# A change to a kernel

A Trainium2 kernel in raw Bass. Each change is traced through the code before it is run; then its result is given, and at the end why.

## The inputs

From the reference program:

~~~python
kernel_name = 'mk_gnn_preln_d4_gnn_r64_111ab1'
~~~

The reference program's inputs, by name, type and shape:

~~~text
x: float32 [100000, 64]
src: int32 [50000]
dst: int32 [50000]
edge_type_16: int32 [50000]
L0_gnn_weight: float32 [16, 64, 64]
L1_gnn_Wl: float32 [3, 64, 64]
L1_gnn_Wr: float32 [3, 64, 64]
L1_gnn_b: float32 [3, 64]
L2_gnn_weight1: float32 [64, 64]
L2_gnn_weight2: float32 [64, 64]
L3_gnn_Wl1: float32 [128, 64]
L3_gnn_bl1: float32 [128]
L3_gnn_Wr1: float32 [128, 64]
L3_gnn_br1: float32 [128]
L3_gnn_att1: float32 [4, 32]
L3_gnn_bias1: float32 [128]
L3_gnn_Wl2: float32 [64, 128]
L3_gnn_bl2: float32 [64]
L3_gnn_Wr2: float32 [64, 128]
L3_gnn_br2: float32 [64]
L3_gnn_att2: float32 [1, 64]
L3_gnn_bias2: float32 [64]
~~~

## The kernel

This version passes the check below. Parts that the changes do not touch are left out, as marked.

~~~python
from contextlib import ExitStack
import numpy as np
import concourse.bass as bass
from concourse import mybir
ALU = mybir.AluOpType
ACT = mybir.ActivationFunctionType
F32 = mybir.dt.float32
F16 = mybir.dt.float16
I32 = mybir.dt.int32
AX_X = mybir.AxisListType.X
P = 128
N = 100000
# ... lines 13 to 21 left out
GROUPS = C // G4
# ... lines 23 to 57 left out
def build_program(nc, x, src, dst, etype, w0, wl, wr, wb, w1, w2, gwl1, gbl1, gwr1, gbr1, gatt1, gbias1,
                  gwl2, gbl2, gwr2, gbr2, gatt2, gbias2, out):
    with ExitStack() as ctx:
# ... lines 61 to 94 left out
        G = sb("G", [P, 2, C * D])
        XB = sb("XB", [P, 2, C * D])
        HH = sb("HH", [P, 2, C * D2])
        R = sb("R", [P, 2, C * D2])
        O = sb("O", [P, 2, C * D2])
        PG = sb("PG", [P, 2, PC * D])
        AT = sb("AT", [P, 2, 512])
        SX = sb("SX", [P, 2, 1024])
        XC = sb("XC", [P, C * D])
# ... lines 104 to 178 left out
        s_turned, s_copied = sem("groups_transposed"), sem("transposed_copied")
# ... lines 180 to 183 left out
        s_scan = sem("chunk_scanned")
        s_patch, s_patched = sem("patch_rows_gathered"), sem("patch_rows_scattered")
        s_prep, s_lone = sem("prep_step"), sem("lone_xl2_stored")
        s_exp, s_elu = sem("exponentials_made"), sem("elu_made")
# ... lines 188 to 211 left out
        ALL = GROUPS * CHUNKS
        def edge_units(v):
            made = [("step0", v), ("back2", v - 3)], [("step1", v - 1), ("sum", v - 1), ("back1", v - 2)], [("step2", v - 2), ("back0", v - 1)]
            return [[(stage, u) for stage, u in part if 0 <= u < ALL] for part in made]
        EDGE_UNITS = [unit for v in range(ALL + 3) for part in edge_units(v) for unit in part]
# ... lines 217 to 248 left out
        IN_LAYERS = Nodes([t[0:NP_, 0:NW] for t in upper] + [spare[0:NP_, j * NW:(j + 1) * NW] for j in range(3)],
                          [SX[0:NP_, j, :] for j in range(2)],
# ... lines 251 to 253 left out
        IN_ATT2 = Nodes([flat[0][0:NP_, j * NW:(j + 1) * NW] for j in range(7)],
# ... lines 255 to 257 left out
                        [[SX[:, k, 0:NW4] for k in range(2)], [SX[:, k, 512:512 + NW4] for k in range(2)],
# ... lines 259 to 264 left out
        def node_units(v, first=EARLY_GROUPS, end=NGROUPS):
            made = [("turn", v), ("step0", v - 1), ("step1", v - 2), ("step2", v - 3), ("back", v - 4)]
            return [(stage, first + w) for stage, w in made if 0 <= w < end - first]
# ... lines 268 to 285 left out
        FEATS_AT_ONCE = 8
# ... lines 287 to 293 left out
        HOT_P = [SX[:].bitcast(F16)[:, b, 0:HOT_COLS * P].rearrange("p (j n) -> p j n", n=P) for b in range(2)]
# ... lines 295 to 297 left out
        MASKED = [SX[:].rearrange("p b n -> p (b n)"), EE[:, 6:, :].rearrange("p k t -> p (k t)")[:, 0:2048]]
        counts, before = {}, {}
# ... lines 300 to 305 left out
        for k, layer in enumerate(LAYERS):
            normed = k >= 2
            plan(layer, ld=TURNS * 16, res=normed * TURNS * 16, st=(1 + normed) * TURNS * 16, tot=TURNS * 16, gath=TURNS * 16 * G4,
                 scan=CHUNKS, ready=GROUPS * CHUNKS + 1, group=GROUPS * CHUNKS + 1, done=(CHUNKS + 2) * normed, ln=normed, carry=1,
                 patch=(2 + normed) * 16, patched=(1 + normed) * 16)
        plan("att1", ld=TURNS * 16, st=TURNS * 16, gath=TURNS * 16 * G4, ready=CHUNKS, group=GROUPS * CHUNKS, patch=16)
        plan("sum1", ld=TURNS * 16, st=TURNS * 16, scan=C * CHUNKS, ready=2 * ALL + 1, group=GROUPS * CHUNKS + 1, carry=1,
             patch=16, patched=32)
        plan("att2", ld=TURNS * 16, done=CHUNKS, patch=16)
        plan("sum2", ld=2 * TURNS * 16, st=TURNS * 16, ready=ALL, carry=1, patch=32, patched=16)
# ... lines 316 to 319 left out
        for name in ("att1", "soft1", "sum1", "sum1 patch", "att2", "soft2", "sum2", "sum2 patch"):
# ... lines 321 to 323 left out
        SUM_LAG = 2
# ... lines 325 to 329 left out
        ELU = [AT[:, 0, :], AT[:, 1, :], XC[:, 0:512], XC[:, 512:1024]]
        TURNED_IN = (0, 1, 4, 5)
# ... lines 332 to 353 left out
        def _(sp):
# ... lines 355 to 432 left out
            def products_out(phase):
                def wait(i, b):
                    sp.wait_ge(s_out, before[phase, "group"] + AHEAD + GROUPS * (i + 1))
# ... lines 436 to 454 left out
            def layer_program(k, layer):
# ... lines 456 to 467 left out
                def body(i, b, last_it, first=False, more=True):
# ... lines 469 to 473 left out
                    if more:
                        sp.wait_ge(s_copied, before[layer, "group"] + GROUPS * (i + 1))
                        right_in(i + 2, b)
                    if not normed:
                        sp.wait_ge(s_out, before[layer, "group"] + AHEAD + GROUPS * (i + 1))
# ... lines 479 to 538 left out
            def sums(i, it, b, more=True):
                sp.wait_ge(s_scan, before["sum1", "scan"] + C * (i + 1))
# ... lines 541 to 543 left out
                products_out("sum1")(i, b)
# ... lines 545 to 547 left out
            for b in range(2):
                sums(CHUNKS - 2 + b, TURNS - 1, b, more=False)
                sp.wait_ge(s_rows[b], 32 * (TURNS + 1))
                sp.wait_ge(s_st[b], before["sum1", "st"] + 16 * TURNS)
            barrier()
            patched("sum1", 2)
# ... lines 554 to 599 left out
        def _(pool):
# ... lines 601 to 644 left out
                    settle()
                    with pool.Fori(0, TURNS) as it:
                        for b in range(2):
                            step.reset()
                            w = 2 * it + b
                            step(pool.tensor_copy(w_record, record[:, bass.ds(w * (4 * C), 4 * C)]))
                            step(pool.tensor_copy(w_place, places[:, bass.ds(w * C, C)]))
                            for j in range(C):
                                pool.indirect_dma_start(sort_rows, bass.IndirectOffsetOnAxis(ap=w_place[:, j:j + 1], axis=0),
                                                        w_record[:, 4 * j:4 * j + 4], None, bounds_check=ROWS - 1,
                                                        oob_is_err=False).then_inc(s_place[b], 16)
                            pool.wait_ge(s_place[b], bit * (TURNS * 16 * C) + it * (16 * C) + 16 * C)
                            settle()
                    pool.dma_start(record, sort_rows.rearrange("(p t) k -> p (t k)", t=TILES)).then_inc(s_move, 16)
                    moved_in_pass(3)
                    pool.drain().then_inc(s_moved, 1)
                step.reset()
            pool.wait_ge(s_order, 1)
            def keep_rows(turn):
                b, to = turn % 2, (xsrc, xdst)[turn // PCHUNKS]
                pool.wait_ge(s_pg[b], 16 * PC * (turn // 2 + 1))
                pool.dma_start(chunk(to, turn % PCHUNKS, PC * D), PG[:, b, :]).then_inc(s_pst[b], 16)
            for turn in range(2 * PCHUNKS):
                b, idx = turn % 2, (srci, dsti)[turn // PCHUNKS]
                if turn >= 2:
                    pool.wait_ge(*kept_rows(turn - 2))
                for j in range(PC):
                    at = turn % PCHUNKS * PC + j
                    gather(PG[:, b, j * D:(j + 1) * D], x, idx[:, at:at + 1], N - 1, s_pg[b])
                    if j == PC // 2 and turn and turn - 1 not in SP_KEEPS:
                        keep_rows(turn - 1)
            keep_rows(2 * PCHUNKS - 1)
            for b in range(2):
                pool.wait_ge(*kept_rows(2 * PCHUNKS - 2 + b))
            pool.wait_ge(s_info, 16)
            def after(phase):
                pool.wait_ge(bar, 4 * BAR[phase])
            def scatter(of, table_, idx, bound, signal):
                return pool.indirect_dma_start(table_, bass.IndirectOffsetOnAxis(ap=idx, axis=0), of, None,
                                               bounds_check=bound, oob_is_err=False).then_inc(signal, 16)
            at_tail, to_tail, last_tail = colsi[:, IX_FTG:IX_FTG + 1], colsi[:, IX_FT:IX_FT + 1], colsi[:, IX_LAST:IX_LAST + 1]
            to_tail4, last_tail4 = colsi[:, IX_FT4:IX_FT4 + 1], colsi[:, IX_LAST4:IX_LAST4 + 1]
            pool.iota(EE[:, 3, :].bitcast(I32), pattern=[[1, TILES]], base=0, channel_multiplier=TILES).then_inc(s_rows_id, 1)
            gather(PG[:, 0, 0:2], node_info, colsi[:, IX_LASTQ:IX_LASTQ + 1], P * LOB * HI - 1, s_patch)
            for t in range(TILES):
                if t == TILES - 48:
                    after("prep")
                    gather(XB[:, 0, 0:D], by_row(resid[0]), at_tail, ROWS - 1, s_first)
                if t == TILES - 24:
                    pool.wait_ge(s_fnorm, 1)
                    scatter(O[:, 0, 0:D], states[0], to_tail, ROWS - 1, s_fput)
                    scatter(XB[:, 0, 0:D], by_row(resid[0]), to_tail, ROWS - 1, s_fput)
                gather(INFO[:, t, :], node_info, srcq[:, t:t + 1], P * LOB * HI - 1, s_infog if t < INFO_LEFT else s_info_left)
            pool.wait_ge(s_fput, 32)
            def gathers(phase, table_, idx, free):
                for i in range(CHUNKS):
                    b = i % 2
                    if i >= 2:
                        free(i, i // 2, b)
                    at = (i if phase in LAYERS else CHUNKS - 1 - i) * C
                    for j in range(C):
                        gather(G[:, b, j * D:(j + 1) * D], table_, idx[:, at + j:at + j + 1], table_.shape[0] - 1, s_g[b][j // G4])
            for k, layer in enumerate(LAYERS):
                normed = k >= 2
                after(layer)
                gathers(layer, states[k][0:2 * ROWS, :], srcq, lambda i, it, b: pool.wait_ge(s_scan, before[layer, "scan"] - 1 + i))
                after(layer + " patch")
                gather(R[:, 0, 0:D], by_row(total[k + 1]), at_tail, ROWS - 1, s_patch)
                gather(HH[:, 0, D:D2], states[k][0:2 * ROWS, :], at_tail, ROWS - 1, s_patch)
                if normed:
                    gather(XB[:, 0, 0:D], by_row(resid[k - 2]), at_tail, ROWS - 1, s_patch)
                    pool.wait_ge(s_done, before[layer, "done"] + CHUNKS + 2)
                else:
                    pool.wait_ge(s_out, before[layer, "group"] + AHEAD + GROUPS * CHUNKS + 1)
                if k < 3:
                    scatter(O[:, 0, 0:D], states[k + 1], to_tail, ROWS - 1, s_patched)
                else:
                    scatter(O[:, 0, 0:D], states[3], to_tail4, 3 * ROWS - 1, s_patched)
                if normed:
                    scatter(XB[:, 0, 0:D], by_row(resid[k - 1]), to_tail, ROWS - 1, s_patched)
# ... lines 725 to 730 stand in the diff
            scatter(O[:, 0, 0:D], states_l2, to_tail, ROWS - 1, s_patched)
            scatter(O[:, 0, C * D:C * D + D], by_row(table_r2), to_tail, ROWS - 1, s_patched)
            after("att2")
            gather(VB[:], by_row(table_r2), last_tail, ROWS - 1, s_patch)
            for i in range(CHUNKS):
                if i >= 4:
                    pool.wait_ge(s_kept_near[i % 4], 16 * (i // 4))
                at = (CHUNKS - 1 - i) * C
                for j in range(C):
                    gather(NEAR[i % 4][:, j * D:(j + 1) * D], states_l2, dsti[:, at + j:at + j + 1], ROWS, s_near[i % 4])
            after("sum2")
            for i in range(CHUNKS):
                b = i % 2
                for j in range(C):
                    if j % G4 == 0:
                        pool.wait_ge(s_ready, before["sum2", "ready"] + GROUPS * i + j // G4 + 1)
                    scatter(O[:, b, j * D:(j + 1) * D], out, dstq[:, i * C + j:i * C + j + 1], N - 1, s_sc[b])
            after("sum2 patch")
            gather(R[:, 0, 0:D], by_row(total_g2), at_tail, ROWS - 1, s_patch)
            gather(XB[:, 0, 0:D], by_row(resid[2]), at_tail, ROWS - 1, s_patch)
            pool.wait_ge(s_sm, SM_STEPS)
            scatter(O[:, 0, 0:D], out, colsi[:, IX_OUT:IX_OUT + 1], N - 1, s_patched)
            pool.wait_ge(s_patched, counts["patched"])
        @block.vector
        def _(dve):
            step = Chain(dve, chv)
            barrier = Barrier(dve)
            cast, tt, ts = dve.tensor_copy, dve.tensor_tensor, dve.tensor_scalar
            def col(k):
                return cols[:, k:k + 1]
            def coli(k):
                return colsi[:, k:k + 1]
            step(dve.memset(zeroh[:], 0.0))
            step(dve.memset(ones[:], 1.0))
            step(dve.memset(epsc[:], EPS))
            step(dve.memset(onec[:], 1.0))
            dve.wait_ge(s_const, 5)
            step(cast(iota_h[:], XC[:, 0:HI + 1].bitcast(I32)))
            step(cast(relc[:], XC[:, 0:RELS // 2].bitcast(I32)))
            step(ts(relc[0:D], relc[0:D], 2.0, None, ALU.mult))
            step(ts(relc[D:P], relc[D:P], 2.0, 1.0, ALU.mult, ALU.add))
            dve.wait_ge(s_dst, 16 * 3)
            step(cast(number, dsti[:]))
            step(dve.memset(few[:], -1.0))
            step(tt(one[:, 1:], number[:, 0:TILES - 1], number[:, 1:], ALU.is_gt))
            step(dve.memset(one[:, 0:1], 0.0))
            dve.tensor_reduce(few[:, 0:1], one, AX_X, ALU.max).then_inc(s_ends, 1)
            dve.wait_ge(s_met, 1)
            ends, out_of_order = all_sums[0:1, :], masked[0:1, :]
            step(cast(ends, PS[0:1, 7, 0:P]))
            step(dve.memset(out_of_order, 0.0))
            step(tt(out_of_order[:, 1:], ends[:, 0:P - 1], PS[0:1, 7, P + 1:2 * P], ALU.is_gt))
            step(tt(out_of_order, out_of_order, PS[0:1, 7, 2 * P:3 * P], ALU.max))
            step(dve.tensor_reduce(few[0:1, 2:3], out_of_order, AX_X, ALU.max))
            cast(few[0:1, 3:4].bitcast(I32), few[0:1, 2:3]).then_inc(s_asked, 1)
            dve.wait_ge(s_asked, SETUP_ASKS)
            disorder = dve.value_load(few[0:1, 3:4].bitcast(I32), min_val=0, max_val=1)
            step.reset()
            with dve.If(disorder > 0):
                dve.wait_ge(s_in, 16 * 6)
                dve.wait_ge(s_moved, 1)
                step(cast(number, as_int.bitcast(I32)))
                for k, of in enumerate((dsti[:], dsti[:], srci[:], tmp[:].bitcast(I32))):
                    step(cast(fields_of[:, k, :], of))
                step(dve.memset(place, 1.0))
                with dve.Fori(0, BITS) as bit:
                    step.reset()
                    key = fields_of[:, 0, :]
                    step(ts(as_int.bitcast(I32), key, 1, None, ALU.bitwise_and))
                    step(cast(one, as_int.bitcast(I32)))
                    step(ts(key, key, 1, None, ALU.logical_shift_right))
                    step(ts(as_int, one, -1.0, 1.0, ALU.mult, ALU.add))
                    step(dve.memset(place, 1.0))
                    step(dve.tensor_tensor_scan(out=zeros, data0=place, data1=as_int, initial=0.0, op0=ALU.mult, op1=ALU.add))
                    cast(few[:, 0:1], zeros[:, TILES - 1:TILES]).then_inc(s_asked, 1)
                    dve.wait_ge(s_moved, bit * PASS_ASKS + 2)
                    step(dve.memset(few[:, 6:7], 0.0))
                    step(dve.tensor_reduce(few[:, 1:2], all_sums, AX_X, ALU.add))
                    step(tt(masked, all_sums, before_me, ALU.mult))
                    step(dve.tensor_reduce(few[:, 2:3], masked, AX_X, ALU.add))
# ... lines 811 to 961 left out
            def scans(out_, in_, flags, initial, width, n=C, backward=False):
                order = slice(None, None, -1) if backward else slice(None)
# ... lines 964 to 967 left out
            def by_parts(out_, in0, in1, op, size=G4):
                n = out_.shape[1]
                for at in range(0, n, size):
                    some = slice(at, min(at + size, n))
                    last = tt(out_[:, some], in0[:, some], in1[:, some], op)
# ... lines 973 to 1081 left out
            def source_rows(some, part):
                tail_at, out_of_src = INFO[:, some, 0], INFO[:, some, 1]
                row, own, s_p, s_t, spare_, of_dst = tmp[:, some], EE[:, 3, some], SRC_P[:, some], SRC_T[:, some], EE[:, 10, some], EE[:, 2, some]
# ... lines 1085 to 1088 left out
                step(cast(srcq[:, some], row))
# ... lines 1090 to 1100 left out
                step(cast(srci[:, some], own))
                step(cast(of_dst, dsti[:, some]))
                step(ts(row, row, float(ROWS), None, ALU.min))
                step(cast(dsti[:, some], row))
                step(tt(of_dst, of_dst, tail[:, some], ALU.mult))
                step(dve.scalar_tensor_tensor(out=of_dst, in0=rest[:, some], scalar=FAR, in1=of_dst, op0=ALU.mult, op1=ALU.add))
                step(cast(dstq[:, some], of_dst))
                dve.wait_ge(s_deg_root, part + 1)
                step(dve.reciprocal(rs_src[:, some], rs_src[:, some]))
            dve.wait_ge(s_infog, 16 * INFO_LEFT)
            source_rows(slice(0, INFO_LEFT), 0)
            dve.wait_ge(s_info_left, 16 * (TILES - INFO_LEFT))
            source_rows(slice(INFO_LEFT, TILES), 1)
# ... lines 1114 to 1117 left out
            def operands(k, i, b, g):
                some = slice(g * G4, (g + 1) * G4)
                r, (left, right) = cut(R[:, b, 0:CD])[:, some], (half[:, some] for half in halves(b, C))
# ... lines 1121 to 1131 left out
            def new_states(k, layer, part, i, b, first, n):
                some, rows_ = slice(first, first + n), slice(first * D, (first + n) * D)
                total_, spread_, dev, inv, shift, diff = (t[:, some] for t in RLN)
                stats_ = RSTATS[:, some]
                at = RNORMS + (k - 2) * (CHUNKS + 1) + part
                dve.wait_ge(s_out, before[layer, "group"] + AHEAD + GROUPS * i + (first + n) // G4)
# ... lines 1138 to 1189 left out
            for k, layer in enumerate(LAYERS):
                normed = k >= 2
                def rows_of(i, it, b, between=None):
# ... lines 1193 to 1195 left out
                    for g in range(GROUPS):
                        dve.wait_ge(s_g[b][g], before[layer, "gath"] + 16 * G4 * (it + 1))
                        if k == 3:
                            some = cut(G[:, b, g * G4 * D:(g + 1) * G4 * D])
                            step(tt(some, some, over(rs_src[:, bass.ds(i * C + g * G4, G4)], D), ALU.mult))
# ... lines 1201 to 1262 left out
                if normed:
                    dve.wait_ge(s_out, before[layer, "group"] + AHEAD + GROUPS * CHUNKS + 1)
# ... lines 1265 to 1299 left out
                for h in range(heads):
                    step(dve.scalar_tensor_tensor(out=Z[:, h, :], in0=first_seg[:], scalar=tz[:, 6, h:h + 1], in1=Z[:, h, :], op0=ALU.mult, op1=ALU.add))
                if spread:
                    for h in range(heads):
                        step(dve.tensor_tensor_scan(out=Y[:, h, ::-1], data0=rest[:, ::-1], data1=Z[:, h, ::-1], initial=0.0, op0=ALU.mult, op1=ALU.max))
                    ts(tz[:, 7, 0:heads], Y[:, 0:heads, 0], col(FT_HAS), None, ALU.mult).then_inc(s_sm, 1)
                    dve.wait_ge(s_sm, at + 10)
                    step(cast(tz[:, 5, 0:heads], PS[:, 3, 0:heads]))
                    for h in range(heads):
                        step(dve.scalar_tensor_tensor(out=Y[:, h, :], in0=last_seg[:], scalar=tz[:, 5, h:h + 1], in1=Y[:, h, :], op0=ALU.mult, op1=ALU.max))
                    return
                step(ts(Z[:, 0:heads, :], Z[:, 0:heads, :], 1e-16, None, ALU.add))
                step(dve.reciprocal(Z[:, 0:heads, :], Z[:, 0:heads, :]))
                step(tt(Y[:, 0:heads, :], Z[:, 0:heads, :], first_tail[:].unsqueeze(1).broadcast_to([P, heads, TILES]), ALU.mult))
                step(dve.tensor_reduce(tz[:, 5, 0:heads], Y[:, 0:heads, :], AX_X, ALU.add))
            def back(i):
                return i * (-1) + (CHUNKS - 1)
            dve.wait_ge(s_patch, before["att1", "patch"] + 16)
            step(cast(HH[:, 1, D:D2], VB[:]))
            def spread(phase, i, it, b, to, initial):
                dve.wait_ge(s_ld[b], before[phase, "ld"] + 16 * (it + 1))
                at = bass.ds(back(i) * C, C)
                step(by_parts(cut(XB[:, b, :]), cut(XB[:, b, :]), over(tail[:, at], D), ALU.mult))
                step(cast(st[:, 0, :], rest[:, at]))
                return scans(to, cut(XB[:, b, :]), st[:, 0, :], initial, D, backward=True)
            def operands1(i, it, b):
                step.reset()
                spread("att1", i, it, b, halves(b, C)[1], HH[:, 1 - b, D:D2]).then_inc(s_ready, 1)
                dve.wait_ge(s_ready, before["att1", "ready"] + 1 + i)
                step(dve.memset(col(SCR), 0.0))
            def scores1(i, it, b):
                dve.wait_ge(s_st[b], before["att1", "st"] + 16 * it)
                step(dve.memset(col(SCR), 0.0))
                for g in range(GROUPS):
                    k = (g + b * GROUPS) % 2
                    at = before["att1", "group"] + GROUPS * i + g
                    dve.wait_ge(s_sums, GROUPS * i + g + 1)
                    dve.scalar_tensor_tensor(out=SX[:, k, 0:512], in0=SX[:, k, 0:512], scalar=0.2, in1=SX[:, k, 0:512],
                                             op0=ALU.mult, op1=ALU.max).then_inc(s_leaky, 1)
                    dve.wait_ge(s_mult, at + 1 + AHEAD)
                    tt(cut(O[:, b, g * 512:(g + 1) * 512], D2), cut(PS[:, 6 + k, :], D2), bl1b[:].unsqueeze(1).broadcast_to([P, G4, D2]),
                       ALU.add).then_inc(s_out, 1)
                dve.wait_ge(s_scored, GROUPS * i + GROUPS)
                step(cast(Ea[:, :, bass.ds(back(i) * C, C)].rearrange("p h j -> p j h"), cut(PS[:, 2 + b, 0:C * HEADS], HEADS)))
            operands1(0, 0, 0)
            with dve.Fori(0, TURNS - 1) as it:
                operands1(2 * it + 1, it, 1)
                scores1(2 * it, it, 0)
                operands1(2 * it + 2, it + 1, 0)
                scores1(2 * it + 1, it, 1)
            operands1(CHUNKS - 1, TURNS - 1, 1)
            scores1(CHUNKS - 2, TURNS - 1, 0)
            scores1(CHUNKS - 1, TURNS - 1, 1)
            step.reset()
            barrier()
            softmax(HEADS, Ea, Eb, Ec, 0, spread=True)
            barrier()
            def weights(i, k):
                some, z = Ea[:, :, i * C:(i + 1) * C], Eb[:, :, i * C:(i + 1) * C]
                if 3 * i + k:
                    dve.wait_ge(s_rscaled, ALPHAS_BEFORE + 3 * i + k)
                if k == 0:
                    made = ts(z, z, 1e-16, None, ALU.add)
                elif k == 1:
                    made = dve.reciprocal(z, z)
                else:
                    made = tt(some, some, z, ALU.mult)
                made.then_inc(s_rscaled, 1)
            def weigh(n, half):
                i, g = divmod(n, GROUPS)
                b, first = i % 2, g * G4 + half * (G4 // 2)
                if g == 0 and half == 0:
                    dve.wait_ge(s_rscaled, ALPHAS_BEFORE + 3 * (i + 1))
                    dve.wait_ge(s_ld[b], before["sum1", "ld"] + 16 * (i // 2 + 1))
                rows_ = head_rows(XL[b][:, first * D2:(first + G4 // 2) * D2])
                share = Ea[:, :, i * C + first:i * C + first + G4 // 2].rearrange("p h j -> p j h").unsqueeze(3).broadcast_to(
                    [P, G4 // 2, HEADS, D2 // HEADS])
                tt(rows_, rows_, share, ALU.mult).then_inc(s_ready, 1)
            def sum_row(n, q):
                i, g = divmod(n, GROUPS)
                b, j = i % 2, g * G4 + q
                if j == 0 and i >= 2:
                    dve.wait_ge(s_st[b], before["sum1", "st"] + 16 * (i // 2))
                if q % 2 == 0:
                    dve.wait_ge(s_ready, before["sum1", "ready"] + 2 * n + q // 2 + 1)
                if i + j:
                    dve.wait_ge(s_scan, before["sum1", "scan"] + i * C + j)
# ... lines 1387 to 1420 stand in the diff
                step(dve.memset(REST[k], 0.0))
            dve.nop().then_inc(s_rest, 1)
            step(cast(by_feature(HH[:, 0, 0:CD])[:, :, 0], VB[:]))
            def node_slot(at):
                for j in slots_at(at):
                    k = EARLY + j
                    if j >= 1 and k - 1 < NCHUNKS:
                        node_scale(k - 1)
                    if k < NCHUNKS:
                        node_stats(k)
                    if j >= NLAG:
                        node_add(k - NLAG)
            def scores2(i, b):
                step.reset()
                one, two = HH[:, 0, 0:CD], HH[:, 1, 0:CD]
                at = slice((CHUNKS - 1 - i) * C, (CHUNKS - i) * C)
                dve.wait_ge(s_ld[b], before["att2", "ld"] + 16 * (i // 2 + 1))
                turned = by_feature(XC[:])
                step(by_parts(turned, XB[:, b, :].rearrange("p (t f) -> p f t", f=D), tail[:, at].unsqueeze(1).broadcast_to([P, D, C]), ALU.mult, FEATS_AT_ONCE))
                step(dve.scalar_tensor_tensor(out=turned[:, :, C - 1], in0=by_feature(one)[:, :, 0], scalar=rest[:, at.stop - 1:at.stop],
                                              in1=turned[:, :, C - 1], op0=ALU.mult, op1=ALU.add))
                node_slot(4 * i)
                dve.wait_ge(s_rest, i + 2)
                flags = REST[i % 2].rearrange("p f t -> p (f t)")
                for f in range(0, CD, FEATS_AT_ONCE * C):
                    some = slice(f, f + FEATS_AT_ONCE * C)
                    last = dve.tensor_tensor_scan(out=one[:, some][:, ::-1], data0=flags[:, some][:, ::-1], data1=XC[:, some][:, ::-1], initial=0.0,
                                                  op0=ALU.mult, op1=ALU.add)
                last.then_inc(s_scan2, 1)
                node_slot(4 * i + 1)
                dve.wait_ge(s_near[i % 4], 16 * C * (i // 4 + 1))
                step(dve.memset(col(SCR), 0.0))
                dve.wait_ge(s_scan2, i + 1)
                step(by_parts(cut(two), cut(NEAR[i % 4]), one.rearrange("p (f t) -> p t f", t=C), ALU.add))
                for g in range(GROUPS):
                    some = two[:, g * G4 * D:(g + 1) * G4 * D]
                    last = dve.scalar_tensor_tensor(out=some, in0=some, scalar=0.2, in1=some, op0=ALU.mult, op1=ALU.max)
                step(last)
                node_slot(4 * i + 2)
                step(by_parts(cut(two), cut(two), attb2[:].unsqueeze(1).broadcast_to([P, C, D]), ALU.mult))
                dve.tensor_reduce(Eb[:, 0, at], cut(two), AX_X, ALU.add).then_inc(s_done, 1)
                node_slot(4 * i + 3)
            for i in range(CHUNKS):
                scores2(i, i % 2)
            step.reset()
            barrier()
            softmax(1, Eb, Ea, Ec, SM_SECOND)
            barrier()
            def result(r, o, xb, n, inverse):
                step(by_parts(cut(o), cut(r), inverse, ALU.mult))
                step(by_parts(cut(o), cut(o), bias2b[:].unsqueeze(1).broadcast_to([P, n, D]), ALU.add))
                return by_parts(cut(o), cut(o), cut(xb), ALU.add)
            def weighted2(i, it, b, first=False):
                step.reset()
                dve.wait_ge(s_ld[b], before["sum2", "ld"] + 32 * (it + 1))
                if not first:
                    dve.wait_ge(s_st[b], before["sum2", "st"] + 16 * it)
                    dve.wait_ge(s_sc[b], it * (16 * C))
                step(dve.memset(col(SCR), 0.0))
                for g in range(GROUPS):
                    rows_, at = slice(g * G4 * D, (g + 1) * G4 * D), bass.ds(i * C + g * G4, G4)
                    some = cut(G[:, b, rows_])
                    step(tt(some, some, over(Eb[:, 0, at], D), ALU.mult))
                    for j in range(g * G4, (g + 1) * G4):
                        row_before = R[:, b, (j - 1) * D:j * D] if j else R[:, 1 - b, CD - D:CD]
                        step(dve.scalar_tensor_tensor(out=R[:, b, j * D:(j + 1) * D], in0=row_before, scalar=same[:, bass.ds(i * C + j, 1)],
                                                      in1=G[:, b, j * D:(j + 1) * D], op0=ALU.mult, op1=ALU.add))
                    result(R[:, b, rows_], O[:, b, rows_], XB[:, b, rows_], G4, over(Ec[:, 0, at], D)).then_inc(s_ready, 1)
            for b in range(2):
                weighted2(b, 0, b, first=True)
            paired(dve, TURNS, weighted2, start=1)
            step.reset()
            barrier()
            dve.wait_ge(s_patch, before["sum2", "patch"] + 32)
            dve.wait_ge(s_carry, before["sum2", "carry"] + 1)
            step(tt(R[:, 0, 0:D], R[:, 0, 0:D], PS[:, 3, 0:D], ALU.add))
            result(R[:, 0, 0:D], O[:, 0, 0:D], XB[:, 0, 0:D], 1, over(tz[:, 5, 0:1], D)).then_inc(s_sm, 1)
            barrier()
        @block.tensor
        def _(pe):
# ... lines 1501 to 1591 left out
            for v in range(ALL + 3):
                if v + 1 < ALL:
# ... lines 1594 to 1597 left out
                if v < ALL:
# ... lines 1599 to 1601 left out
                if v < ALL:
# ... lines 1603 to 1612 left out
            def turn(phase, i, b, g, n=G4, freed=None):
                if phase in LAYERS or phase == "sum1":
# ... lines 1615 to 1619 left out
                if 2 <= g < GROUPS:
                    pe.wait_ge(*(freed(i, g - 2) if freed else (s_copied, before[phase, "group"] + GROUPS * i + g - 1)))
# ... lines 1622 to 1624 left out
                last.then_inc(s_turned, 1)
            def multiply(phase, i, b, g, weights, bias, width, n=G4, to_bank=None, ready=None):
                k = (g + b * GROUPS) % 2
                at = before[phase, "group"] + GROUPS * i + g
                if ready is None:
                    pe.wait_ge(s_copied, before[phase, "group"] + GROUPS * i + g + 1)
# ... lines 1631 to 1677 left out
            for k, layer in enumerate(LAYERS):
# ... lines 1679 to 1683 left out
                made = products(layer, *how, beside=early_nodes if k >= 2 else None)
                def counted(i, it, b):
# ... lines 1686 to 1690 left out
                    made(i, it, b)
# ... lines 1692 to 1695 left out
                else:
                    for i in range(CHUNKS):
                        made(i, i // 2, i % 2)
# ... lines 1699 to 1705 left out
            def sums1(i, b, g):
                k = (g + b * GROUPS) % 2
                at = before["att1", "group"] + GROUPS * i + g
# ... lines 1709 to 1715 left out
            def scored1(i, b, g):
                k = (g + b * GROUPS) % 2
                pe.wait_ge(s_leaky, GROUPS * i + g + 1)
                for q in range(G4):
                    at = (g * G4 + q) * HEADS
                    last = pe.matmul(PS[:, 2 + b, at:at + HEADS], SX[:, k, q * P:(q + 1) * P], ATTD[:], start=True, stop=True,
# ... lines 1722 to 1751 left out
            def turn1(n, rows_, width=G4):
                if n >= 4:
                    pe.wait_ge(s_exp, n - 3)
                for q in range(width):
                    last = pe.transpose(PS[:, TURNED_IN[n % 4], q * P:(q + 1) * P], rows_[:, q * D2:(q + 1) * D2], ident[:])
                last.then_inc(s_turned, 1)
            def multiply1(n, width=G4):
                k = n % 2
                pe.wait_ge(s_elu, n + 1 + AHEAD)
                pe.wait_ge(s_out, before["sum1", "group"] + n + 1)
                for q in range(width):
                    pe.matmul(PS[:, 6 + k, q * D2:(q + 1) * D2], ELU[n % 4][:, q * P:(q + 1) * P], WG2[:], start=q == 0, stop=False,
# ... lines 1764 to 1766 left out
            for n in range(ALL + 2):
                if n < ALL:
                    i, g = divmod(n, GROUPS)
                    pe.wait_ge(s_scan, before["sum1", "scan"] + G4 * (n + 1))
# ... lines 1771 to 1775 left out
            pe.wait_ge(s_ready, before["sum1", "ready"] + 2 * ALL + 1)
            turn1(ALL, HH[:, 0, 0:D2], 1)
            multiply1(ALL, 1)
# ... lines 1779 to 1789 left out
        def _(act):
# ... lines 1791 to 1895 left out
            for v in range(GROUPS * (CHUNKS + 2)):
                if v + 1 < ALL:
# ... lines 1898 to 1904 left out
                if v < ALL:
# ... lines 1906 to 1913 left out
            for part, some in enumerate((slice(0, INFO_LEFT), slice(INFO_LEFT, TILES))):
                act.wait_ge(s_deg_in, part + 1)
                act.activation(rs_src[:, some], INFO[:, some, 1], ACT.Sqrt).then_inc(s_deg_root, 1)
            barrier()
            def copy(phase, i, b, g, n=G4):
                k = (g + b * GROUPS) % 2
                at = before[phase, "group"] + GROUPS * i + g
                act.wait_ge(s_turned, at + 1)
                act.wait_ge(s_mult, at + 1)
                act.copy(AT[:, k, 0:n * P], PS[:, 4 + k, 0:n * P]).then_inc(s_copied, 1)
            def multiplied(phase, i, g):
                act.wait_ge(s_mult, before[phase, "group"] + GROUPS * i + g + 1 + AHEAD)
# ... lines 1926 to 2047 left out
            def score_sums(phase, i, b, g):
# ... lines 2049 to 2052 left out
                act.activation(SX[:, k, 0:512], PS[:, k, :], ACT.Identity, bias=blc[:, 0:1]).then_inc(s_sums, 1)
            def scores1(i, it, b):
                def left(g):
                    act.wait_ge(s_g[b][g], before["att1", "gath"] + 16 * G4 * (it + 1))
                    some = slice(g * G4, (g + 1) * G4)
                    act.copy(cut(HH[:, b, :], D2)[:, some, 0:D], cut(G[:, b, :])[:, some]).then_inc(s_left, 1)
# ... lines 2059 to 2071 left out
            def exponential(n, width=G4):
                some, turned_ = slice(0, width * P), PS[:, TURNED_IN[n % 4], 0:width * P]
                act.wait_ge(s_turned, before["sum1", "group"] + n + 1)
                if n >= 4:
                    act.wait_ge(s_mult, before["sum1", "group"] + AHEAD + n - 3)
                act.activation(ELU[n % 4][:, some], turned_, ACT.Relu, bias=bias1c[:])
                act.wait_ge(s_elu, n + 1)
                act.activation(SX[:, n % 2, some], turned_, ACT.Exp, bias=bias1c[:]).then_inc(s_exp, 1)
            def second_operands(n, width=G4):
# ... lines 2081 to 2084 left out
                act.wait_ge(s_mult, before["sum1", "group"] + n + 1 + AHEAD)
# ... lines 2086 to 2089 left out
            for n in range(ALL + 2):
                if n < ALL:
# ... lines 2092 to 2095 left out
            exponential(ALL, 1)
            second_operands(ALL, 1)
# ... lines 2098 to 2142 left out
~~~

## The check

Each version is built for the chip and then run in the instruction-level simulator with its race detector on. The run must end, and the outputs must be finite and agree with the reference within bounds. A version can fail by a data race, a semaphore race, a deadlock, NaN or inf, wrong values, a read of memory that it has not written, or a refusal by the build. The simulator fills memory that was never written with NaN and refuses most reads of bytes that still belong to an earlier tile.

## Change 1, to the kernel above

~~~diff
--- before.py
+++ after.py
@@ -725,6 +725,12 @@
             after("att1")
             gather(VB[:], states[3], last_tail4, 3 * ROWS - 1, s_patch)
             gathers("att1", states[3], srci, lambda i, it, b: pool.wait_ge(s_left, GROUPS * (i - 1)))
+            after("soft1")
+            for n in range(ALL):
+                pool.wait_ge(s_exp, n + 1)
+                exps = SX[:, n % 2, 0:512]
+                step(pool.tensor_scalar(exps, exps, 1.0, None, ALU.min))
+                pool.tensor_tensor(ELU[n % 4], ELU[n % 4], exps, ALU.add).then_inc(s_elu, 1)
             after("sum1 patch")
             gather(HH[:, 0, 0:D2], by_row(total_g1, D2), at_tail, ROWS - 1, s_patch)
             pool.wait_ge(s_out, before["sum1", "group"] + AHEAD + GROUPS * CHUNKS + 1)
@@ -1387,34 +1393,27 @@
                 row_before = R[:, b, (j - 1) * D2:j * D2] if j else R[:, 1 - b, (C - 1) * D2:]
                 dve.scalar_tensor_tensor(out=R[:, b, j * D2:(j + 1) * D2], in0=row_before, scalar=same[:, i * C + j:i * C + j + 1],
                                          in1=XL[b][:, j * D2:(j + 1) * D2], op0=ALU.mult, op1=ALU.add).then_inc(s_scan, 1)
-            def elu(n, some):
-                dve.wait_ge(s_exp, n + 1)
-                return dve.scalar_tensor_tensor(out=ELU[n % 4][:, some], in0=SX[:, n % 2, some], scalar=1.0, in1=ELU[n % 4][:, some],
-                                                op0=ALU.min, op1=ALU.add)
             dve.sem_inc(s_elu, AHEAD)
             for k in range(3):
                 weights(0, k)
             for half in range(2):
                 weigh(0, half)
-            for n in range(ALL + SUM_LAG):
+            for n in range(ALL):
                 i, g = divmod(n, GROUPS)
                 for q in range(G4):
-                    if n < ALL:
-                        sum_row(n, q)
-                    if q < 2 and n + 1 < ALL:
-                        weigh(n + 1, q)
+                    sum_row(n, q)
+                    if q % 2 == 0 and n + 1 < ALL:
+                        weigh(n + 1, q // 2)
                     if q == 1 and 1 <= g <= 3 and i + 1 < CHUNKS:
                         weights(i + 1, g - 1)
-                    if q >= 2 and n >= SUM_LAG:
-                        made = elu(n - SUM_LAG, slice((q - 2) * 256, (q - 1) * 256))
-                        if q == 3:
-                            made.then_inc(s_elu, 1)
             step.reset()
             barrier()
             dve.wait_ge(s_patch, before["sum1", "patch"] + 16)
             dve.wait_ge(s_carry, before["sum1", "carry"] + 1)
             tt(HH[:, 0, 0:D2], HH[:, 0, 0:D2], PS[:, 3, 0:D2], ALU.add).then_inc(s_ready, 1)
-            elu(ALL, slice(0, P)).then_inc(s_elu, 1)
+            dve.wait_ge(s_exp, ALL + 1)
+            dve.scalar_tensor_tensor(out=ELU[ALL % 4][:, 0:P], in0=SX[:, ALL % 2, 0:P], scalar=1.0, in1=ELU[ALL % 4][:, 0:P],
+                                     op0=ALU.min, op1=ALU.add).then_inc(s_elu, 1)
             barrier()
             dve.wait_ge(s_patch, before["att2", "patch"] + 16)
             for k in range(2):
~~~

### Trace

**Step 1, inventory.**
- Pool hunk: after the "att1" gathers, adds `after("soft1")` and a loop over `n in range(ALL)`. It waits on `s_exp`, takes the min in place on `SX[:, n % 2, 0:512]` under `step`, adds into `ELU[n % 4]` (halves of AT, or XC columns 0:512 and 512:1024), and increments `s_elu`.
- Vector hunk a: removes `elu` with its `dve.wait_ge(s_exp, n + 1)`. `dve.sem_inc(s_elu, AHEAD)` stays.
- Vector hunk b: the loop runs ALL trips rather than ALL + SUM_LAG. The second `weigh` moves from q = 1 to q = 2, and the ELU pieces leave.
- Vector hunk c: the patch ELU for n = ALL is written out, with its wait on `s_exp >= ALL + 1` and its increment of `s_elu`.

**Step 2, operands on Pool.** AT, SX and XC come from `sb`, so no operand is in PSUM. Min against 1.0 and an elementwise add are ordinary forms. The widths agree: 512 in SX and 512 in each ELU entry. The values are min(exp, 1) + relu, as before. Legality closes here.

**Step 3, read after write inside Pool.** Does the add see the minimum? `step(pool.tensor_copy(w_place, ...))` is followed directly by DMAs that read `w_place`, and the Vector code relies on the same form. So `step` attaches an increment and then waits. Its definition is left out, but that use fits this reading. The last printed action on the chain before this loop is `step.reset()`.

**Step 4, reuse of SX and ELU.** Exp(n) waits `s_elu >= n + 1`. With the initial AHEAD, that means the ELU of n - AHEAD is done; two SX slots need AHEAD of at most 2, as they did before. For n = 0 the initial increment meets the wait. For a middle n, the Pool add follows the stepped minimum, and its increment frees the slot. Relu(n) into `ELU[n % 4]` waits for multiply n - 4, which itself waited `s_elu >= n - 4 + 1 + AHEAD`. Both reuses remain ordered.

**Step 5, two engines incrementing s_elu.** Can Pool's first increment pass the Vector `sem_inc`? Pool needs `s_exp >= 1`, ACT's Exp(0) needs `s_elu >= 1`, and only the Vector `sem_inc` can supply that. At the end, multiply1(ALL - 1) waits `s_elu >= ALL + AHEAD`, so PE consumes all of Pool's increments before it can reach the phase barrier. Vector makes its increment for ALL after that barrier. PE's exact barrier line is left out, but `multiply1(ALL, 1)` stands after its wait on Vector's post-barrier `s_ready`. No semaphore race shows.

**Step 6, Pool progress.** `after("soft1")` waits on `bar`, which four other engines advance (`4 * BAR[phase]`), so Pool does not hold up the barrier. Its next work is `after("sum1 patch")`, which comes later than the loop. Pool issued nothing else during sum1. No deadlock.

**Step 7, the weigh order.** `sum_row(n, 2)` waits for `s_ready` at 2n + 2. The second half of n is now issued at trip n - 1, q = 2, still earlier. For n = 0 both halves are issued before the loop; for n = 1 they come from trip 0, q = 0 and q = 2. The last trip issues none. The first `weigh` of chunk i + 1 stays at q = 0 of the last group, and the last `weights` stays at g = 3, q = 1. The passing code needs the same thing there, so GROUPS must exceed 4. This one holds.

**Step 8, waits that left Vector.** The old trip n, from n = 2, waited `s_exp >= n - 1` at q = 2. ACT's Exp(m) waits `s_turned` for m, so that wait also told Vector that PE had finished transposing group n - 2 out of R. Which wait now tells Vector that PE is finished with R?

Vector writes `R[:, b, j * D2:(j + 1) * D2]` at chunk i, and the bytes of chunk i - 2 lie in the same half. PE's loop waits `s_scan >= G4 * (n + 1)` and reads the summed rows through `turn1`. The remaining waits in `sum_row` are these:
- `s_st[b]` at 16 * (i // 2).
- `s_ready`, incremented by Vector itself.
- `s_scan`, incremented by Vector itself.

`weigh` adds `s_rscaled`, also Vector's own, and `s_ld[b]`. Only `s_st` and `s_ld` can carry anything from PE.

**Step 9, what s_st and s_ld carry.** SP's `sums(i)` first waits `s_scan >= C * (i + 1)`, has three lines left out, then calls `products_out("sum1")(i, b)`, whose wait is on `s_out`. The plan for sum1 has one store of 16 per turn on `s_st`. The tail waits separately on `s_rows[b]` in units of 32, which fits the two halves of the product rows. `s_st` is then the store of R, issued after `s_scan` and before the product wait. That fits Vector waiting on `s_st` before it writes R.

For i = 2, b = 0: the store of chunk 0 needs `s_scan >= C`, Vector's own count. If the load of chunk 2 is among the three lines too, it needs only the same. Vector could then write `R[:, 0, 0:D2]` with no path from PE's transpose of group 0. For a middle i, SP's serial order gives the products of chunk i - 3 at best, not chunk i - 2.

**Step 10, does anything hold PE close?** PE's `turn1(n)` for n >= 4 waits `s_exp >= n - 3`, so Pool's two passes per group also slow PE. The Trainium skill's GPSIMD page puts a two-input add near twice the Vector time. Vector no longer waits for that work, so PE can trail while Vector runs on. The store waits for DMA completion, but that is independent of PE. The gap is both unordered and likely in time. The placement of the load is left out; if it stood after `products_out`, `s_ld` would close the gap.

**Step 11, the patch ELU.** Vector waits `s_exp >= ALL + 1` before reading SX and ELU, as the removed function did. Its input comes from HH after its own `s_ready`, PE's transpose and ACT's Exp. Closed.

**Step 12, weighing.** Pool's in-place work, the counters and the patch hold on the printed lines. The fault is the lost back-pressure: from chunk 2 Vector can overwrite R while PE's transpose of chunk 0 is unordered with it. The forecast is a data race on R; the main doubt is the hidden SP lines.

Verdict before the run: it fails with a data race (chance of passing: 27 in 100).

### Result

The version failed with a data race.

~~~text
RaceCondition: Single-core race (core 0)
WRITE(R) without proper synchronization with prior op READ(R) which is PE instruction #11640, but this WRITE is only synchronized with PE instructions through #11639.
Prior Instruction I-39437 :  PE Matmult wait:S[chunk_scanned]>=60 out=[dt.float32@PS_set:[[4096, 128], [1, 128]]] in=[dt.float32@ident_set:[[128, 128], [1, 128]], dt.float32@R_set:[[7168, 128], [1, 128]]] start_tensor_calc=True stop_tensor_calc=True is_transpose=True tile_size=(128, 128) tile_position=(0, 0) 
Current Instruction I-25378 : DVE TensorScalarPtr wait:S[chunk_scanned]>=112 out=[dt.float32@R_set:[[7168, 128], [1, 128]]] in=[dt.float32@R_set+7040:[[7168, 128], [1, 128]], dt.float32@same_set+56:[[392, 128], [1, 1]], dt.float32@G_set:[[3584, 128], [1, 128]]] op0=AluOpType.mult reverse0=False op1=AluOpType.add reverse1=False apply_transpose=False is_tensor_scalar_addr=False is_scalar_tensor_tensor=True is_tensor_tensor_scan=False negate_second_output=False  update:S[chunk_scanned]++1
~~~

## Trying a fix

Steps 8 and 9 found this fault. Vector's write with `chunk_scanned` >= 112 is `sum_row` at i = 2, j = 0; PE's read, waiting for 60, is `turn1(0)`. A repair must wait for the transpose two chunks back; `s_turned` signals that directly, per group.

~~~diff
--- before.py
+++ after.py
@@ -1385,4 +1385,6 @@
                 i, g = divmod(n, GROUPS)
                 b, j = i % 2, g * G4 + q
+                if q == 0 and i >= 2:
+                    dve.wait_ge(s_turned, before["sum1", "group"] + n - 2 * GROUPS + 1)
                 if j == 0 and i >= 2:
                     dve.wait_ge(s_st[b], before["sum1", "st"] + 16 * (i // 2))
~~~

From chunk 2 on, each group of R is written only after PE has transposed the group 2 * GROUPS earlier. The count matches the base in `exponential`. That transpose needs only earlier scans and earlier ELU work, so no cycle appears. The patch group stays behind the barrier. The remaining risk is a second fault hidden by this one, likely in Pool's chain or its `s_elu` increments, whose surrounding lines are partly left out. Chance of passing: 84 in 100.

The patched version passed the check.

The run confirms that the Vector wait on `s_turned` orders the reuse of R, and it shows no second fault; the patched version was not run on a chip. The patch cures the fault and keeps the ELU on Pool. It gives up only the unordered overlap. The forecast says that the transpose "needs only earlier scans and earlier ELU work". PE's `multiply1` for earlier groups also waits on `s_out`, so the work that raises `s_out` counts too. That appears to be ACT's `second_operands`, whose increment is in left-out lines. That no cycle exists therefore rests on the run, which ended, and not on the printed lines alone.

## Why change 1 failed

The deciding rule is from the Trainium skill's architecture page: engines run in parallel and are ordered only by semaphores. Before the change, `elu(n - SUM_LAG, ...)` waited on `s_exp` in Vector's own stream. By trip 14 it had reached `s_exp >= 12`, so all seven groups of chunk 0 had been transposed.

A chip has the same unordered overwrite, and Pool's pace can hold PE back through `s_elu` and `s_exp`. Whether the overlap occurs in time is not run.

The trace in hindsight. The forecast before the change was run was right. Step 8 decided it: it listed the wait that left Vector, saw that it also carried PE's progress on `R`, and checked each remaining wait. Step 9 named the exact write. Both steps hold.

Step 9 inferred the place of the store in `sums` from the plan, with three lines left out, and step 10 left open whether the load stands after `products_out`. The result settles that neither `s_st` nor `s_ld` orders the write of chunk 2 behind that transpose. Step 3 rested on the unseen definition of `step`, and step 5 partly on PE's unseen barrier line. The patched version keeps the Pool loop and its counters unchanged, so the check accepts both.

To carry over. When work moves to another engine, take each wait that leaves with it and check which later accesses, such as the reuse of a buffer, relied on it indirectly.
